# A change to a kernel

A Trainium2 kernel in raw Bass. Each change is traced through the code before it is run; then its result is given, and at the end why.

## The inputs

From the reference program:

~~~python
kernel_name = 'mk_flamingo_gated_d2_seqx_r8_3d45a7'
~~~

The reference program's inputs, by name, type and shape:

~~~text
x: float32 [8, 128, 512]
ctx_4096: float32 [8, 128, 512]
mask_1x1xSxS2_ff0: float32 [1, 1, 128, 128]
g_xattn: float32 [2]
g_ffn: float32 [2]
L0_ffn_W_base: float32 [512, 512]
L0_ffn_b_base: float32 [512]
L0_ffn_W_gate: float32 [8, 512]
L0_ffn_A: float32 [8, 16, 512]
L0_ffn_B: float32 [8, 512, 16]
L1_xattn_Wq: float32 [4096, 512]
L1_xattn_Wk: float32 [1024, 512]
L1_xattn_Wv: float32 [1024, 512]
L1_xattn_Wo: float32 [512, 4096]
L1_xattn_q_norm_w: float32 [128]
L1_xattn_k_norm_w: float32 [128]
L1_ffn_lora_A: float32 [8, 16, 512]
L1_ffn_lora_B: float32 [8, 512, 16]
L1_ffn_W: float32 [512, 512]
L1_ffn_bias: float32 [512]
L1_ffn_lora_weights: float32 [8]
~~~

## The kernel

This version passes the check below. Parts that the changes do not touch are left out, as marked.

~~~python
from contextlib import ExitStack
import concourse.bass as bass
from concourse import mybir
F32 = mybir.dt.float32
F32R = mybir.dt.float32r
ALU = mybir.AluOpType
ACT = mybir.ActivationFunctionType
AX = mybir.AxisListType
P = 128
B = 8
D = 512
CH = D // P
G = 8
HG = 4
# ... lines 15 to 18 left out
BL = P // 32
# ... lines 20 to 26 stand in the diff
        return
    eng.wait_ge(sem, value)
    if hold and not isinstance(value, int):
        eng.nop(nofuse=True)
def cols(start, n):
    return slice(start, start + n) if isinstance(start, int) else bass.ds(start, n)
def flamingo_kernel(nc, x, ctx_n, ctx_t, mask, gates, dft_d, wbase_d, wag_d, bb_d, bcat_d,
                    wq_d, wkv_d, wo_d, qn_d, kn_d, lA_d, lB_d, lw_d, w1_d, b1_d, out):
    N = G * B
# ... lines 36 to 42 stand in the diff
        def sem(name):
            return top.enter_context(nc.semaphore(name))
        def sb(name, shape, dt=F32):
            return top.enter_context(nc.sbuf_tensor(name, shape, dt))
        pair = [top.enter_context(nc.psum_tensor(f"pair{i}", [P, 1024], F32)) for i in range(4)]
        bank = [pair[i // 2][:, i % 2 * 512:(i % 2 + 1) * 512] for i in range(8)]
# ... lines 49 to 57 stand in the diff
            bcat, bb = early("bcat", [P, D]), early("bb", [P, D])
            wlagn, wT = early("wlagn", [P, CH, P]), early("wT", [P, D])
            nx, ctxt = early("nx", [P, D]), early("ctxt", [P, CH, P])
            ctxn = early("ctxn", [P, 2, D])
            n1, n2T = early("n1", [P, D]), early("n2T", [P, D])
        wo_raw = sb("wo_raw", [P, HG, D])
# ... lines 64 to 79 left out
        cT_lo = sb("cT_lo", [P, CH, B * P], F32R)
# ... lines 81 to 86 stand in the diff
        qksq = sb("qksq", [P, HG + 1, P])
# ... lines 88 to 113 left out
        dft = sb("dft", [P, N_DFT, P])
# ... lines 115 to 141 left out
        g_stat = sb("g_stat", [P, 6])
# ... lines 143 to 153 stand in the diff
            return wi_bank if b < B - 1 else route_bank
        s_bank = bank[0].rearrange("p (i t) -> p i t", i=BL)
        o_bank, y_bank = bank[6], bank[7]
# ... lines 157 to 178 left out
        ld_c = [sem(f"a_ctx_loaded{i}") for i in range(2)]
        ld_ct = sem("a_ctx_turned_loaded")
        ld_dft = [sem(f"a_dft_loaded{i}") for i in range(2)]
        ld_w = [sem(f"a_weights_loaded{i}") for i in range(4)]
        consts = sem("a_consts")
# ... lines 184 to 188 left out
        f_root = sem("a_f_root")
# ... lines 190 to 196 stand in the diff
        lag9 = sem("a_ninth_steps")
# ... lines 198 to 203 left out
        o_prod = sem("a_out_products")
        o_sum = sem("a_out_sums")
# ... lines 206 to 221 left out
        g_root = sem("a_g_root")
        g_norm = sem("a_g_norm")
# ... lines 224 to 243 left out
        qkv_done = sem("c_qkv")
# ... lines 245 to 289 left out
        H = P // 2
        def xb(b):
            return xres[:, b * D:(b + 1) * D]
        def has(b):
            return 0 <= b < B
        def on(n):
            return 0 <= n < N
        def batch(n, first):
            return n - first if 0 <= n - first < B else None
        def chunk(n, first):
# ... lines 300 to 318 stand in the diff
            @block.sync
            def _(sp):
                def load_batches(i):
                    a, z = CUTS[i], CUTS[i + 1]
# ... lines 323 to 337 stand in the diff
                load_turned_ctx(0)
# ... lines 339 to 351 left out
                for b in range(3, B):
                    if b > 3:
                        load_ctx(b)
# ... lines 355 to 360 stand in the diff
                    sp.wait_ge(wkv_l, 2 * g)
# ... lines 362 to 396 left out
                for n in range(-1, N + 1):
# ... lines 398 to 415 stand in the diff
                            load_wo(g + 1, h)
                    if n == (G - 2) * B + WKV_AT + 1:
# ... lines 418 to 435 left out
            def _(pool):
                pool.memset(prod1[:, 0:P], 0.0).then_inc(zeros, 1)
                pool.memset(neghalf[:], -0.5).then_inc(consts, 1)
# ... lines 439 to 445 stand in the diff
                    pool.wait_ge(root, 3 * n + 1)
# ... lines 447 to 449 left out
                    pool.tensor_scalar(sc[:, 1:2], mv[:, 0:1], sc[:, 0:1], -1.0, ALU.mult,
                                       ALU.mult).then_inc(root, 1)
# ... lines 452 to 455 left out
                def g_scale(b):
                    scale_and_shift(g_stats, g_root, g_norm, g_mv, g_sc, b)
                def low_turned_ctx(b):
                    here = slice(b * P, (b + 1) * P)
                    pool.wait_ge(ct_hi, b + 1)
                    pool.tensor_tensor(cT_lo[:, :, here], ctxt[:], cT_hi[:, :, here].bitcast(F32),
                                       ALU.subtract).then_inc(ct_lo, 1)
                def low_rows(b):
                    here = slice(b * P, (b + 1) * P)
                    pool.wait_ge(g_hi, b + 1)
                    pool.tensor_tensor(nT_lo[:, :, here], turned_rows(b).rearrange("p (c t) -> p c t", c=CH),
                                       nT_hi[:, :, here].bitcast(F32), ALU.subtract).then_inc(g_lo, 1)
                def add_bias(b):
# ... lines 469 to 471 left out
                    pool.tensor_tensor(xb(b), xb(b), bb[:], ALU.add).then_inc(h_bias, 1)
                def lag_weights(b):
                    pool.wait_ge(picked, PICK * b + 4)
                    pool.tensor_tensor(wlagn[:], wlag[:], wrec[:].unsqueeze(2).broadcast_to([P, CH, P]),
                                       ALU.mult).then_inc(w_norm, 1)
                def sums(b):
# ... lines 478 to 484 stand in the diff
                        w = slice(i * D, (i + 1) * D)
                        pool.tensor_tensor(wkv_lo[g % 2][:, w], wkv_raw[:, w], wkv_hi[g % 2][:, w].bitcast(F32),
                                           ALU.subtract).then_inc(wkv_l, 1)
                def low_wq(g, c):
# ... lines 489 to 494 left out
                    pool.tensor_tensor(wq_lo[k], wq_raw[:, c, :], wq_hi[k].bitcast(F32),
                                       ALU.subtract).then_inc(wq_l, 1)
                def low_wo(g, h):
# ... lines 498 to 503 left out
                def norm_probs(n):
                    need(pool, recip, n + 1)
                    pool.tensor_tensor(prob[:], prob[:], erec[:].unsqueeze(2).broadcast_to([P, BL, P]),
                                       ALU.mult).then_inc(normed, 1)
                def inverse_norms(n):
                    need(pool, qk_ss, n + 1)
                    pool.tensor_scalar(qkse[:], qkss[:], P * RMS_EPS, None, ALU.add).then_inc(qk_eps, 1)
                    need(pool, qk_eps, n + 1)
                    need(pool, qk_nat, n)
                    pool.tensor_tensor(qkr[:], qkse[:], neghalf[:, 0:HG + 1], ALU.pow).then_inc(qk_root, 1)
# ... lines 514 to 528 left out
                def a_slot(b):
# ... lines 530 to 544 left out
                    if has(b - 3):
                        low_rows(b - 3)
                    if has(b - 2):
                        g_scale(b - 2)
# ... lines 549 to 584 stand in the diff
                def last_slot(n):
                    if n == N - 3:
                        norm_probs(n - 1)
# ... lines 588 to 623 left out
                low_rows(5)
                g_scale(6)
                add_bias(7)
# ... lines 627 to 633 stand in the diff
                    act.wait_ge(root, 3 * b + 3)
                    act.activation(dst, xb(b), ACT.Identity, bias=sc[:, 1:2], scale=sc[:, 0:1]).then_inc(done, 1)
                def high_turned_ctx(b):
# ... lines 637 to 652 stand in the diff
                    act.wait_ge(top_neg, b + 1)
                    act.wait_ge(picked, PICK * b + 2)
                    for j in range(CH):
                        act.activation(corr_bank[:, j * P:(j + 1) * P], corr_bank[:, j * P:(j + 1) * P], ACT.Exp,
                                       bias=ntop[:, j:j + 1]).then_inc(e_lag, 1)
                def copy_lags(b):
                    act.wait_ge(w_trans, b + 1)
                    act.activation(wT[:], wi_bank, ACT.Copy).then_inc(w_copied, 1)
                def copy_rows(b):
                    act.wait_ge(h_trans, b + 1)
                    act.activation(n1T[:].rearrange("p c t -> p (c t)"), h_bank, ACT.Copy).then_inc(h_copied, 1)
                def route_exponents(b):
                    act.wait_ge(h_step, ROUTE * b + 2)
                    act.activation(two[:, 0:2], lg8[:, 0:2], ACT.Copy).then_inc(h_exp, 1)
                    act.activation(nlg[:], lg8[:, 0:1], ACT.Copy, scale=-1.0).then_inc(h_exp, 1)
# ... lines 668 to 672 left out
                def high_rows(b):
# ... lines 674 to 679 left out
                def high_wkv(g):
                    act.wait_ge(ld_wkv, 16 * g + 16)
                    need(act, qkv_done, B * (g - 1))
                    if g == 1:
                        act.wait_ge(f_out, B)
                    act.activation(wkv_hi[g % 2][:], wkv_raw[:], ACT.Copy).then_inc(wkv_h, 1)
                def high_wq(g, c):
                    act.wait_ge(ld_wq[c], 16 * g + 16)
                    need(act, qkv_done, B * (g - 1))
                    if g == 1 and c == 0:
                        act.wait_ge(h_out, B)
                    act.activation(wq_hi[g % 2 * CH + c], wq_raw[:, c, :], ACT.Copy).then_inc(wq_h, 1)
                def high_wo(g, h):
# ... lines 693 to 700 left out
                def high_out(n):
                    need(act, o_done, n + 1)
                    need(act, y_done, n)
                    act.activation(oT_hi[:], o_bank, ACT.Copy).then_inc(o_h, 1)
                def high_probs(n):
                    act.wait_ge(p_in[n % 2], landed(n))
                    need(act, o_done, n)
                    act.activation(pT_hi[:], pTf[:], ACT.Copy).then_inc(p_h, 1)
                def exponents(n):
# ... lines 710 to 715 left out
                def squares(n):
                    need(act, qkv_done, n + 1)
                    need(act, qk_ss, n)
                    act.activation(qksq[:], qk_bank(n), ACT.Square).then_inc(qk_sq, 1)
                def scale_keys(n):
                    act.wait_ge(qk_in[n % 2], landed(n))
                    need(act, s_done, n)
                    act.activation(kT[:].rearrange("p (i y) -> p i y", i=BL), qkT[n % 2][:, :, HG, :], ACT.Copy,
                                   scale=wqk[:]).then_inc(k_h, 1)
                def high_v(n):
                    need(act, qkv_done, n + 1)
                    need(act, o_done, n - 3)
                    if n >= 3:
                        act.wait_ge(qk_nat, n + 1)
                    act.activation(v_hi[:, n % RING, :], v_bank(n), ACT.Copy).then_inc(v_h, 1)
                def high_batch(b):
                    act.wait_ge(turned, b + 1)
                    act.activation(tT_hi[:, :, b * P:(b + 1) * P], t_bank.rearrange("p (c t) -> p c t", c=CH),
                                   ACT.Copy).then_inc(t_h, 1)
                def high_weights(c):
                    act.wait_ge(we_sum, c + 1)
                    act.wait_ge(qkv_done, N - 4)
                    act.activation(we_hi[:, c, :], w1[:, c, :], ACT.Copy).then_inc(we_h, 1)
                def a_slot(b):
                    if has(b - 3):
                        high_rows(b - 3)
                    if has(b - 2):
                        copy_hw(b - 2)
# ... lines 744 to 752 stand in the diff
                        for c in (2 * b - 6, 2 * b - 5):
                            high_wq(0, c)
# ... lines 755 to 766 left out
                    if b == 0:
                        high_turned_ctx(0)
# ... lines 769 to 822 stand in the diff
                        scale_keys(n)
                        high_probs(n - 2)
                        high_v(n + 1)
# ... lines 826 to 855 left out
# ... lines 856 to 863 stand in the diff
# ... lines 864 to 889 left out
                scale_keys(0)
# ... lines 891 to 897 stand in the diff
# ... lines 898 to 900 left out
                def q_transform(b):
# ... lines 902 to 914 stand in the diff
# ... lines 915 to 920 left out
                def turn_hw(b):
                    pe.wait_ge(h_step, ROUTE * (b + 1))
                    pe.wait_ge(h_copied, b + 1)
                    pe.transpose(h_bank[:, 0:P], hw[:], dft[:, IDENT, :]).then_inc(hw_trans, 1)
                def inverse(b):
                    pe.wait_ge(o_sum, 2 * b + 2)
                    pe.matmul(wr_bank, dft[:, O_INV1, :], op[0][:], start=True, stop=False)
                    pe.matmul(wr_bank, dft[:, O_INV2, :], op[2][:], start=False, stop=True).then_inc(f_out, 1)
                def base_products(b, chunks=range(CH)):
                    need(pe, h_added, b)
                    for c in chunks:
                        pe.matmul(base_bank, n1T[:, c, :], wbase[:, c, :], start=(c == 0), stop=False)
# ... lines 933 to 963 left out
                def turn_out(b):
# ... lines 965 to 974 left out
                def scores(n):
# ... lines 976 to 978 left out
                    if n == 0:
                        pe.wait_ge(f_added, B)
                        pe.wait_ge(o_prod, 4 * B)
# ... lines 982 to 985 left out
                def project_q(n, chunks):
# ... lines 987 to 993 stand in the diff
# ... lines 994 to 1001 left out
                def project_kv(n):
                    g, even, here = n // B, n // B % 2, at(n)
                    need(pe, qk_nat, last_in_buf(n))
# ... lines 1005 to 1011 stand in the diff
# ... lines 1012 to 1020 left out
                def project_qkv(n):
                    project_q(n, range(CH))
                    project_kv(n).then_inc(qkv_done, 1)
                def project_out(n):
# ... lines 1025 to 1039 left out
                def probs_v(n):
# ... lines 1041 to 1080 left out
                def a_slot(b):
# ... lines 1082 to 1089 left out
                    turn_lags(b)
# ... lines 1091 to 1097 stand in the diff
                    if has(b - 1):
                        turn_rows(b - 1)
# ... lines 1100 to 1137 stand in the diff
                        project_qkv(n + 2)
                        turn_batch(0)
                        scores(n)
# ... lines 1141 to 1169 left out
                pe.wait_ge(zeros, 1)
# ... lines 1171 to 1188 stand in the diff
                inverse(6)
                base_products(5)
                project_q(0, (1, 2))
# ... lines 1192 to 1195 left out
                project_q(0, (3,)).then_inc(qkv_done, 1)
# ... lines 1197 to 1203 left out
                project_q(1, range(CH))
                turn_rows(7)
# ... lines 1206 to 1217 stand in the diff
                    spread(b, stat, done)
# ... lines 1219 to 1234 left out
                    f_last(b)
# ... lines 1236 to 1243 stand in the diff
                        t = dve.max(top8[:, j, :], corr_bank[:, j * P:(j + 1) * P])
# ... lines 1245 to 1265 left out
                def add_lagged(b):
                    dve.wait_ge(f_out, b + 1)
                    dve.scalar_tensor_tensor(xb(b), wr_bank, gate[:, 0:1], xb(b), ALU.mult, ALU.add).then_inc(f_added, 1)
                    dve.wait_ge(f_added, b + 1)
                    statistics(b, h_stat, h_mv, h_stats, h_root)
                def add_routed(b):
                    dve.wait_ge(h_out, b + 1)
                    dve.wait_ge(h_bias, b + 1)
                    dve.scalar_tensor_tensor(xb(b), base_bank, gate[:, 1:2], xb(b), ALU.mult, ALU.add).then_inc(h_added, 1)
# ... lines 1275 to 1289 stand in the diff
                    dve.tensor_copy(lg[:, 0:E], route_bank[:, ER:ER + E]).then_inc(h_step, 1)
                    dve.wait_ge(h_step, n + 1)
                    dve.max(lg8[:], lg[:, 0:E]).then_inc(h_step, 1)
                def route_last(b):
# ... lines 1294 to 1303 left out
                    dve.scalar_tensor_tensor(hw[:].rearrange("p (e r) -> p e r", e=E),
                                             route_bank[:, 0:ER].rearrange("p (e r) -> p e r", e=E), rrec[:],
                                             rw[:].unsqueeze(2).broadcast_to([P, E, R]), ALU.mult,
                                             ALU.mult).then_inc(h_step, 1)
# ... lines 1308 to 1310 left out
                def add_out(n):
# ... lines 1312 to 1324 left out
                def mask_and_max(n):
# ... lines 1326 to 1331 left out
                def low_probs(n):
                    need(dve, p_h, n + 1)
                    dve.tensor_tensor(pT_lo[:], pTf[:], pT_hi[:].bitcast(F32), ALU.subtract).then_inc(p_l, 1)
                def turn_probs(n):
                    need(dve, normed, n + 1)
                    if n > 0:
                        dve.wait_ge(p_out[(n - 1) % 2], BL * landed(n - 1))
                    dve.transpose(p_blocks[:].rearrange("p (j i y) -> p i j y", j=BL, i=BL),
                                  prob[:].rearrange("p i (j z) -> p i j z", j=BL)).then_inc(p_turned, 1)
                def low_out(n):
                    need(dve, o_h, n + 1)
                    dve.tensor_tensor(oT_lo[:], o_bank, oT_hi[:].bitcast(F32), ALU.subtract).then_inc(o_l, 1)
                def reciprocals(n):
                    need(dve, exped, n + 1)
                    need(dve, normed, n)
                    dve.reciprocal(erec[:], esum[:]).then_inc(recip, 1)
                def sum_squares(n):
                    need(dve, qk_sq, n + 1)
                    need(dve, qk_eps, n)
                    dve.tensor_reduce(qkss[:], qksq[:], AX.X, ALU.add).then_inc(qk_ss, 1)
                def low_v(n):
                    need(dve, v_h, n + 1)
                    dve.tensor_tensor(v_lo[:, n % RING, :], v_bank(n), v_hi[:, n % RING, :].bitcast(F32),
                                      ALU.subtract).then_inc(v_l, 1)
                def scale_qk(n):
                    need(dve, qk_root, n + 1)
                    need(dve, qk_turned, n)
                    dve.tensor_tensor(qkn[:], qk_bank(n), qkr[:].unsqueeze(2).broadcast_to([P, HG + 1, P]),
                                      ALU.mult).then_inc(qk_nat, 1)
                def turn_qk(n):
# ... lines 1362 to 1392 left out
                def a_slot(b):
# ... lines 1394 to 1410 left out
                    if has(b - 1):
                        route_first(b - 1)
                    if b >= 2 and has(b + 2):
# ... lines 1414 to 1461 stand in the diff
                        dve.tensor_scalar(coef[:], lw[:], 2.0, None, ALU.mult).then_inc(coefd, 1)
                        dve.wait_ge(coefd, 1)
                        dve.tensor_scalar(lBc, lBc, coef[:], None, ALU.mult).then_inc(coefd, 1)
                    if n == STAT:
                        norm_batch(0)
                def last_slot(n):
                    if n == N - 3:
# ... lines 1469 to 1477 left out
                        dve.tensor_scalar(bg, bg, gate[:, 3:4], None, ALU.mult).then_inc(coefd, 1)
# ... lines 1479 to 1548 left out
                dve.tensor_scalar(wqk[:], wqk[:], norm_w[:, 1:2], None, ALU.mult).then_inc(wqk_done, 1)
# ... lines 1550 to 1561 left out
                turn_qk(1)
                sum_squares(2)
                dve.wait_ge(ld_mask, 16)
# ... lines 1565 to 1587 stand in the diff
    import concourse.bacc as bacc
    from concourse.bass_utils import run_bass_kernel_spmd
    a = {k: np.asarray(v) for k, v in inputs.items()}
# ... lines 1591 to 1631 left out
~~~

## The check

Each version is built for the chip and then run in the instruction-level simulator with its race detector on. The run must end, and the outputs must be finite and agree with the reference within bounds. A version can fail by a data race, a semaphore race, a deadlock, NaN or inf, wrong values, a read of memory that it has not written, or a refusal by the build. The simulator fills memory that was never written with NaN and refuses most reads of bytes that still belong to an earlier tile.

## Change 1, to the kernel above

~~~diff
--- before.py
+++ after.py
@@ -20,7 +20,7 @@
 NEG = -(2.0 ** 127)
 LN_EPS = 1e-5
 RMS_EPS = 1e-5
-(K_FWD, V_RE, V_IM, W_RE, W_IM, C_INV1, C_INV2, O_INV1, O_INV2, IDENT) = range(10)
+(Q_FWD, K_FWD, V_ODD, W_RE, W_IM, C_INV1, C_INV2, O_INV1, O_INV2, IDENT) = range(10)
 N_DFT = 10
 def need(eng, sem, value, hold=False):
     if isinstance(value, int) and value <= 0:
@@ -36,7 +36,6 @@
     RING = 4
     WKV_AT, WO_AT = 0, 3
     WQ_AT = {1: (0,), 2: (1,), 4: (2,), 5: (3,)}
-    FIRST_WQ_AT = {4: (0, 1), 5: (2, 3)}
     FOLD = N - B
     STAT = N - B + 4
     with ExitStack() as top:
@@ -49,9 +48,9 @@
         with ExitStack() as first:
             def early(name, shape):
                 return first.enter_context(nc.sbuf_tensor(name, shape, F32))
-            kfa = early("kfa", [P, 2, D])
+            spec0 = early("spec0", [P, 2, D])
             prod1, prod2 = (early(f"prod{i}", [P, D]) for i in range(2))
-            kfb = early("kfb", [P, 4, D])
+            spec1, spec2 = (early(f"spec{i}", [P, 2, D]) for i in (1, 2))
             rest8, rest9, n1T, wlag = (early(n, [P, CH, P]) for n in ("rest8", "rest9", "n1T", "wlag"))
             op = [early(f"op{i}", [P, D]) for i in range(4)]
             wbase = early("wbase", [P, CH, D])
@@ -81,6 +80,7 @@
         gate = sb("gate", [P, 4])
         ident = sb("ident", [P, P])
         neghalf = sb("neghalf", [P, 8])
+        turn_sign = sb("turn_sign", [P, 1])
         wq_raw = sb("wq_raw", [P, CH, D])
         wkv_raw = sb("wkv_raw", [P, CH * 2 * P])
         norm_w = sb("norm_w", [P, 2])
@@ -143,11 +143,13 @@
         g_mv = sb("g_mv", [P, 2])
         g_sc = sb("g_sc", [P, 2])
         n2 = sb("n2", [P, D])
-        wr_bank, wi_bank, k_banks, corr_bank = bank[0], bank[1], (bank[3], bank[2]), bank[4]
+        wr_bank, wi_bank, k_bank, odd_bank, corr_bank = bank[0], bank[1], bank[3], bank[2], bank[4]
         h_bank, base_bank, route_bank = bank[5], bank[6], bank[7]
         eg = route_bank[:, ER + 2 * E:ER + 3 * E]
         def turned_rows(b):
             return n2T[:] if b < B - 1 else dft[:, W_IM:W_IM + CH, :].rearrange("p m t -> p (m t)")
+        def spec(b):
+            return (spec0, spec1, spec2)[b % 3]
         def q_spectrum(b):
             return base_bank if b == 1 else corr_bank
         def n2_bank(b):
@@ -190,7 +192,9 @@
         f_norm = sem("a_f_norm")
         q_fwd = sem("a_q_transformed")
         k_fwd = sem("a_ctx_transformed")
+        s_fwd = sem("a_ctx_odd_transformed")
         k_copied = sem("a_ctx_dfts_copied")
+        s_copied = sem("a_ctx_odd_copied")
         c_prod = sem("a_corr_products")
         corr = sem("a_corr_ready")
         picked = sem("a_lag_steps")
@@ -300,19 +304,11 @@
             return n - first if 0 <= n - first < CH else None
         def at(n):
             return slice(n % B * P, (n % B + 1) * P)
-        def slots(first_slot, slot, last_slot):
-            for n in range(1, 4):
-                first_slot(n)
-            for n in range(4, N - 3):
+        def slots(slot, last_slot):
+            for n in range(1, N - 3):
                 slot(n)
             for n in range(N - 3, N + 3):
                 last_slot(n)
-        def wkv_at(n):
-            return on(n) and on(n + B) and n == (3 if n < B else n // B * B + WKV_AT)
-        def wq_at(n):
-            if not on(n) or not on(n + B):
-                return ()
-            return (FIRST_WQ_AT if n < B else WQ_AT).get(n % B, ())
         def landed(n):
             return 16 * (n // 2 + 1)
         with nc.Block() as block:
@@ -323,15 +319,16 @@
                     sp.dma_start(xres[:, a * D:z * D].rearrange("p (b d) -> p b d", d=D),
                                  x[a:z].rearrange("b p d -> p b d")).then_inc(ld_x[i], 16)
                 def load_ctx(b):
-                    need(sp, k_fwd, 3 * (b - 1))
+                    need(sp, k_fwd, b - 1)
+                    need(sp, s_fwd, b - 1)
                     sp.dma_start(ctxn[:, b % 2, :], ctx_n[b]).then_inc(ld_c[b % 2], 16)
                 def load_turned_ctx(b):
                     need(sp, ct_lo, b)
                     sp.dma_start(ctxt[:].rearrange("p c t -> p (c t)"), ctx_t[b]).then_inc(ld_ct, 16)
                 load_batches(0)
-                sp.dma_start(dft[:, 0:V_IM + 1, :], dft_d[:, 0:V_IM + 1, :]).then_inc(ld_dft[0], 16)
+                sp.dma_start(dft[:, 0:V_ODD + 1, :], dft_d[:, 0:V_ODD + 1, :]).then_inc(ld_dft[0], 16)
                 load_ctx(0)
-                sp.dma_start(dft[:, V_IM + 1:N_DFT, :], dft_d[:, V_IM + 1:N_DFT, :]).then_inc(ld_dft[1], 16)
+                sp.dma_start(dft[:, V_ODD + 1:N_DFT, :], dft_d[:, V_ODD + 1:N_DFT, :]).then_inc(ld_dft[1], 16)
                 load_batches(1)
                 load_ctx(1)
                 sp.dma_start(gates_in[:], gates[:]).then_inc(ld_g, 16)
@@ -355,6 +352,7 @@
                     load_turned_ctx(b - 1)
                 load_turned_ctx(B - 1)
                 sp.wait_ge(corr, B)
+                sp.wait_ge(o_prod, 4 * (B - 1))
                 for h in range(HG):
                     sp.dma_start(wo_raw[:, h, :], wo_d[h]).then_inc(ld_wo[h], 16)
                 def load_wkv(g):
@@ -398,18 +396,18 @@
                     g, b = n // B, n % B
                     if on(n + 1):
                         write_qk(n + 1)
-                    if on(n + 1) and n in (2, N - 2):
+                    if on(n + 1) and (n < 2 or n == N - 2):
                         read_qk(n + 1)
                     if on(n - 1):
                         write_probs(n - 1)
-                    if on(n + 1) and n not in (2, N - 2):
+                    if on(n + 1) and 2 <= n < N - 2:
                         read_qk(n + 1)
                     if on(n - 1):
                         read_probs(n - 1)
                     if n > 0 and g + 2 < G:
-                        if wkv_at(n - 1):
+                        if b == WKV_AT + 1:
                             load_wkv(g + 2)
-                        for c in wq_at(n - 1):
+                        for c in WQ_AT.get(b - 1, ()):
                             load_wq(g + 2, c)
                     if n > 0 and g + 1 < G and b == WO_AT + 1:
                         for h in range(HG):
@@ -439,7 +437,9 @@
                 pool.memset(ninth[:], NEG).then_inc(consts, 1)
                 pool.memset(lg[:], NEG).then_inc(consts, 1)
                 pool.memset(two[:], NEG).then_inc(consts, 1)
-                pool.wait_ge(consts, 4)
+                pool.memset(turn_sign[:], -1.0).then_inc(consts, 1)
+                pool.wait_ge(consts, 5)
+                pool.memset(turn_sign[0:1, :], 1.0).then_inc(consts, 1)
                 def scale_and_shift(stats, root, norm, mv, sc, n):
                     pool.wait_ge(stats, 2 * n + 2)
                     pool.tensor_scalar(mv[:, 1:2], mv[:, 1:2], LN_EPS, None, ALU.add).then_inc(root, 1)
@@ -478,7 +478,7 @@
                     pool.wait_ge(o_prod, 4 * b + 2)
                     pool.tensor_tensor(op[0][:], op[0][:], op[1][:], ALU.add).then_inc(o_sum, 1)
                     pool.wait_ge(o_prod, 4 * b + 4)
-                    pool.tensor_tensor(op[2][:], op[2][:], op[3][:], ALU.subtract).then_inc(o_sum, 1)
+                    pool.tensor_tensor(op[2][:], op[2][:], op[3][:], ALU.add).then_inc(o_sum, 1)
                 def low_wkv(g, halves=(0, 1)):
                     pool.wait_ge(wkv_h, g + 1)
                     for i in halves:
@@ -549,36 +549,32 @@
                     sums(b)
                     if b > 0 and has(b + 2):
                         f_scale(b + 2)
-                def first_slot(n):
-                    norm_probs(n - 1)
-                    if n == 1:
-                        low_wo(0, 0)
-                        inverse_norms(3)
-                        low_wo(0, 1)
-                    elif n == 2:
-                        g_scale(B - 1)
-                        low_wo(0, 2)
-                        inverse_norms(4)
-                        low_wo(0, 3)
-                    else:
-                        low_rows(B - 1)
-                        inverse_norms(5)
-                        low_wkv(1)
                 def slot(n):
                     g = n // B
-                    norm_probs(n - 1)
+                    following = on(n) and on(n + B)
+                    if on(n - 1):
+                        norm_probs(n - 1)
                     if n == STAT:
                         d_scale(0)
-                    if wkv_at(n):
+                    if n == 1 or following and n % B == WKV_AT:
                         low_wkv(g + 1)
-                    for c in wq_at(n):
-                        low_wq(g + 1, c)
-                    if n > B and n % B == WO_AT:
+                    if following:
+                        for c in WQ_AT.get(n % B, ()):
+                            low_wq(g + 1, c)
+                    if n == 1:
+                        g_scale(B - 1)
+                    if n == 3:
+                        low_rows(B - 1)
+                    if on(n) and n > B and n % B == WO_AT:
                         for h in range(1, HG):
                             low_wo(g, h)
-                    inverse_norms(n + 2)
-                    if n > B and n % B == WO_AT - 1:
+                    if on(n + 2):
+                        inverse_norms(n + 2)
+                    if on(n) and n > B and n % B == WO_AT - 1:
                         low_wo(g, 0)
+                    if n == 2:
+                        for h in range(HG):
+                            low_wo(0, h)
                     c = chunk(n, FOLD + 2)
                     if c is not None:
                         low_weights(c)
@@ -627,7 +623,7 @@
                 inverse_norms(1)
                 low_rows(6)
                 inverse_norms(2)
-                slots(first_slot, slot, last_slot)
+                slots(slot, last_slot)
             @block.scalar
             def _(act):
                 def normalise(dst, b, sc, root, done):
@@ -637,16 +633,17 @@
                     act.wait_ge(ld_ct, 16 * b + 16)
                     act.activation(cT_hi[:, :, b * P:(b + 1) * P], ctxt[:], ACT.Copy).then_inc(ct_hi, 1)
                 def copy_spectrum(b):
-                    need(act, c_prod, 2 * b)
-                    act.wait_ge(k_fwd, 3 * b + 1)
-                    act.activation(kfa[:, 0, :], k_banks[0], ACT.Copy).then_inc(k_copied, 1)
+                    need(act, o_prod, 4 * (b - 2))
+                    act.wait_ge(k_fwd, b + 1)
+                    act.activation(spec(b)[:, 0, :], k_bank, ACT.Copy).then_inc(k_copied, 1)
                 def copy_swapped(b):
-                    act.activation(kfa[0:H, 1, :], k_banks[0][H:P, :], ACT.Copy).then_inc(k_copied, 1)
-                    act.activation(kfa[H:P, 1, :], k_banks[0][0:H, :], ACT.Copy).then_inc(k_copied, 1)
-                def copy_quarter(b, i):
-                    need(act, o_prod, 4 * (b - 1))
-                    act.wait_ge(k_fwd, 3 * b + 2 + i)
-                    act.activation(kfb[:, b % 2 * 2 + i, :], k_banks[1 - i], ACT.Copy).then_inc(k_copied, 1)
+                    act.activation(spec(b)[0:H, 1, :], k_bank[H:P, :], ACT.Copy).then_inc(k_copied, 1)
+                    act.activation(spec(b)[H:P, 1, :], k_bank[0:H, :], ACT.Copy).then_inc(k_copied, 1)
+                def copy_odd(b):
+                    act.wait_ge(c_prod, 2 * b + 2)
+                    act.wait_ge(s_fwd, b + 1)
+                    act.activation(spec(b)[H:P, 0, :], odd_bank[H:P, :], ACT.Copy).then_inc(s_copied, 1)
+                    act.activation(spec(b)[H:P, 1, :], odd_bank[0:H, :], ACT.Copy).then_inc(s_copied, 1)
                 def lag_exponents(b):
                     act.wait_ge(picked, PICK * b + 1)
                     act.activation(ntop[:], top8[:, :, 0], ACT.Copy, scale=-1.0).then_inc(top_neg, 1)
@@ -744,9 +741,6 @@
                     if b >= 2:
                         act.wait_ge(q_fwd, b + 1)
                         normalise(nx[:], b + 1, f_sc, f_root, f_norm)
-                    if b == 0:
-                        copy_quarter(1, 0)
-                        copy_quarter(1, 1)
                     if b == 2:
                         high_wkv(0)
                     if b in (3, 4):
@@ -769,54 +763,44 @@
                         normalise(nx[:], 2, f_sc, f_root, f_norm)
                     if b > 0:
                         high_turned_ctx(b + 1)
+                    copy_odd(b + 1)
                     lag_exponents(b + 1)
                     if b == 0:
                         high_turned_ctx(1)
-                    if has(b + 2):
-                        copy_quarter(b + 2, 0)
-                        copy_quarter(b + 2, 1)
-                def first_slot(n):
-                    if n == 1:
-                        scale_keys(1)
-                        squares(3)
+                def slot(n):
+                    g, b, c = n // B, n % B, chunk(n, FOLD + 2)
+                    following = on(n) and on(n + B)
+                    if on(n - 3):
+                        high_out(n - 3)
+                    if on(n) and n > B and b == WO_AT:
+                        for h in range(1, HG):
+                            high_wo(g, h)
+                    if on(n):
+                        scale_keys(n)
+                    if on(n - 2):
+                        high_probs(n - 2)
+                    if n >= 2 and on(n + 1):
+                        high_v(n + 1)
+                    if n == 2:
                         for h in range(HG):
                             high_wo(0, h)
-                        exponents(1)
-                    elif n == 2:
-                        scale_keys(2)
-                        high_v(3)
-                        squares(4)
-                        high_probs(0)
-                        normalise(n2[:], B - 1, g_sc, g_root, g_norm)
-                        high_out(0)
-                        scale_keys(3)
-                        high_rows(B - 1)
-                        exponents(2)
-                    else:
-                        high_probs(1)
-                        high_v(4)
-                        high_wkv(1)
-                        squares(5)
-                        exponents(3)
-                def slot(n):
-                    g, b, c = n // B, n % B, chunk(n, FOLD + 2)
-                    high_out(n - 3)
-                    if n > B and b == WO_AT:
-                        for h in range(1, HG):
-                            high_wo(g, h)
-                    scale_keys(n)
-                    high_probs(n - 2)
-                    high_v(n + 1)
-                    if wkv_at(n):
+                    if following and b == WKV_AT:
                         high_wkv(g + 1)
-                    for k in wq_at(n):
-                        high_wq(g + 1, k)
+                    if following:
+                        for k in WQ_AT.get(b, ()):
+                            high_wq(g + 1, k)
                     if c is not None:
                         high_weights(c)
-                    squares(n + 2)
-                    if n > B and b == WO_AT - 1:
+                    if on(n + 2):
+                        squares(n + 2)
+                    if n == 1:
+                        normalise(n2[:], B - 1, g_sc, g_root, g_norm)
+                    if on(n) and n > B and b == WO_AT - 1:
                         high_wo(g, 0)
-                    exponents(n)
+                    if on(n):
+                        exponents(n)
+                    if n == 2:
+                        high_rows(B - 1)
                 def last_slot(n):
                     if n == N - 3:
                         high_out(n - 3)
@@ -856,8 +840,7 @@
                 normalise(nx[:], 0, f_sc, f_root, f_norm)
                 copy_spectrum(0)
                 copy_swapped(0)
-                copy_quarter(0, 0)
-                copy_quarter(0, 1)
+                copy_odd(0)
                 act.wait_ge(q_fwd, 1)
                 normalise(nx[:], 1, f_sc, f_root, f_norm)
                 act.wait_ge(ld_g, 16)
@@ -891,7 +874,8 @@
                 squares(2)
                 high_v(2)
                 exponents(0)
-                slots(first_slot, slot, last_slot)
+                high_wkv(1)
+                slots(slot, last_slot)
             @block.tensor
             def _(pe):
                 def three_pass(out, l_hi, l_lo, r_hi, r_lo, start, stop):
@@ -902,13 +886,14 @@
                     pe.wait_ge(f_norm, b + 1)
                     if b >= 2:
                         pe.wait_ge(picked, PICK * b - 1)
-                    pe.matmul(q_spectrum(b), dft[:, K_FWD, :], nx[:], start=True, stop=True).then_inc(q_fwd, 1)
-                def ctx_transform(b, i):
-                    if i == 0:
-                        pe.wait_ge(ld_c[b % 2], 16 * (b // 2) + 16)
-                    need(pe, k_copied, (5 * b, 5 * b - 1, 5 * b + 3)[i])
-                    pe.matmul(k_banks[i % 2], dft[:, K_FWD + i, :], ctxn[:, b % 2, :], start=True,
-                              stop=True).then_inc(k_fwd, 1)
+                    pe.matmul(q_spectrum(b), dft[:, Q_FWD, :], nx[:], start=True, stop=True).then_inc(q_fwd, 1)
+                def ctx_transform(b):
+                    pe.wait_ge(ld_c[b % 2], 16 * (b // 2) + 16)
+                    need(pe, k_copied, 3 * b)
+                    pe.matmul(k_bank, dft[:, K_FWD, :], ctxn[:, b % 2, :], start=True, stop=True).then_inc(k_fwd, 1)
+                def ctx_odd(b):
+                    need(pe, s_copied, 2 * b)
+                    pe.matmul(odd_bank, dft[:, V_ODD, :], ctxn[:, b % 2, :], start=True, stop=True).then_inc(s_fwd, 1)
                 def correlation(b):
                     pe.wait_ge(c_prod, 2 * b + 2)
                     if b == 1:
@@ -987,7 +972,7 @@
                     g, even, here = n // B, n // B % 2, at(n)
                     need(pe, qk_nat, last_in_buf(n))
                     if n == 0:
-                        pe.wait_ge(k_copied, 5 * B)
+                        pe.wait_ge(s_copied, 2 * B)
                     if n == 3:
                         pe.wait_ge(picked, PICK * B - 1)
                     if n < B:
@@ -1005,7 +990,7 @@
                     need(pe, v_h, last_in_buf(n))
                     need(pe, v_l, last_in_buf(n))
                     if n == 0:
-                        pe.wait_ge(k_copied, 5 * B)
+                        pe.wait_ge(k_copied, 3 * B)
                     if n == 3:
                         pe.wait_ge(hw_copied, B)
                     if n < B:
@@ -1091,7 +1076,7 @@
                     if has(b - 2):
                         routed_product(b - 2)
                     if b < 2:
-                        ctx_transform(b + 2, 0)
+                        ctx_transform(b + 2)
                     lag_transforms(b)
                     if b == 0:
                         correlation(1)
@@ -1100,38 +1085,32 @@
                     if b == B - 2:
                         project_kv(0)
                     if b >= 2 and has(b + 2):
-                        ctx_transform(b + 2, 0)
+                        ctx_transform(b + 2)
                     if has(b - 1):
                         router(b - 1)
                     if b > 0:
                         correlation(b + 1)
-                    if has(b + 2):
-                        ctx_transform(b + 2, 1)
+                    ctx_odd(b + 1)
+                    if has(b - 2):
+                        turn_out(b - 2)
                     if b == B - 2:
                         project_q(0, (0,))
-                    if has(b - 2):
-                        turn_out(b - 2)
-                    if has(b + 2):
-                        ctx_transform(b + 2, 2)
-                def first_slot(n):
+                def slot(n):
+                    if on(n - 3):
+                        probs_v(n - 3)
                     if n == 1:
+                        base_products(B - 1, (2, 3))
                         routed_product(B - 1)
-                    project_q(n + 2, range(CH))
-                    if n == 3:
-                        probs_v(0)
-                    project_kv(n + 2).then_inc(qkv_done, 1)
-                    if n == 3:
-                        turn_out(B - 1)
-                    scores(n)
-                    if n == 3:
-                        project_out(0)
-                def slot(n):
-                    probs_v(n - 3)
-                    project_qkv(n + 2)
-                    scores(n)
+                    if on(n + 2):
+                        project_qkv(n + 2)
+                    if on(n):
+                        scores(n)
                     if chunk(n, FOLD) is not None:
                         fold(chunk(n, FOLD), n)
-                    project_out(n - 3)
+                    if n == 2:
+                        turn_out(B - 1)
+                    if on(n - 3):
+                        project_out(n - 3)
                 def last_slot(n):
                     if n == N - 3:
                         probs_v(n - 3)
@@ -1171,18 +1150,15 @@
                 for i in range(WARM):
                     pe.matmul(h_bank[:, 0:P], prod1[:, 0:P], prod1[:, 0:P], start=True, stop=True)
                 pe.wait_ge(ld_dft[0], 16)
-                ctx_transform(0, 0)
+                ctx_transform(0)
                 q_transform(0)
-                ctx_transform(0, 1)
+                ctx_odd(0)
                 pe.wait_ge(ld_dft[1], 16)
-                ctx_transform(0, 2)
+                ctx_transform(1)
                 correlation(0)
-                ctx_transform(1, 0)
-                ctx_transform(1, 1)
                 q_transform(1)
                 for i in range(8):
                     pe.matmul(h_bank[:, 0:P], dft[:, IDENT, :], dft[:, IDENT, :], start=True, stop=True)
-                ctx_transform(1, 2)
                 for b in range(B - 1):
                     a_slot(b)
                 turn_hw(5)
@@ -1206,12 +1182,12 @@
                 project_kv(1).then_inc(qkv_done, 1)
                 router(7)
                 turn_out(6)
-                base_products(7)
+                base_products(7, (0, 1))
                 project_q(2, range(CH))
                 turn_hw(7)
                 project_kv(2).then_inc(qkv_done, 1)
                 scores(0)
-                slots(first_slot, slot, last_slot)
+                slots(slot, last_slot)
             @block.vector
             def _(dve):
                 def statistics(b, stat, mv, done, root):
@@ -1236,8 +1212,8 @@
                 def corr_product(b, i):
                     if i == 0:
                         dve.wait_ge(q_fwd, b + 1)
-                        dve.wait_ge(k_copied, 5 * b + 3)
-                    dve.tensor_tensor((prod1, prod2)[i][:], q_spectrum(b), kfa[:, i, :], ALU.mult).then_inc(c_prod, 1)
+                        dve.wait_ge(k_copied, 3 * b + 3)
+                    dve.tensor_tensor((prod1, prod2)[i][:], q_spectrum(b), spec(b)[:, i, :], ALU.mult).then_inc(c_prod, 1)
                 def pick_lags(b):
                     dve.wait_ge(corr, b + 1)
                     for j in range(CH):
@@ -1275,15 +1251,18 @@
                     dve.wait_ge(h_added, b + 1)
                     statistics(b, g_stat, g_mv, g_stats, g_root)
                 def out_products(b):
-                    k = b % 2 * 2
-                    dve.wait_ge(k_copied, 5 * b + 5)
+                    re, im = (spec(b)[:, i, :] for i in range(2))
+                    dve.wait_ge(s_copied, 2 * b + 2)
+                    if b == 0:
+                        dve.wait_ge(consts, 6)
                     need(dve, f_out, b)
                     dve.wait_ge(w_fwd, 2 * b + 1)
-                    dve.tensor_tensor(op[0][:], wr_bank, kfb[:, k, :], ALU.mult).then_inc(o_prod, 1)
+                    dve.tensor_tensor(op[0][:], wr_bank, re, ALU.mult).then_inc(o_prod, 1)
                     dve.wait_ge(w_fwd, 2 * b + 2)
-                    dve.tensor_tensor(op[1][:], wi_bank, kfb[:, k + 1, :], ALU.mult).then_inc(o_prod, 1)
-                    dve.tensor_tensor(op[2][:], wr_bank, kfb[:, k + 1, :], ALU.mult).then_inc(o_prod, 1)
-                    dve.tensor_tensor(op[3][:], wi_bank, kfb[:, k, :], ALU.mult).then_inc(o_prod, 1)
+                    dve.tensor_tensor(op[1][:], wi_bank, im, ALU.mult).then_inc(o_prod, 1)
+                    dve.tensor_tensor(op[2][:], wr_bank, im, ALU.mult).then_inc(o_prod, 1)
+                    dve.scalar_tensor_tensor(op[3][:], wi_bank, turn_sign[:], re, ALU.mult,
+                                             ALU.mult).then_inc(o_prod, 1)
                 def route_first(b):
                     n = ROUTE * b
                     dve.wait_ge(h_low, b + 1)
@@ -1414,48 +1393,35 @@
                         f_last(b + 2)
                     if has(b - 1):
                         route_last(b - 1)
-                def first_slot(n):
-                    reciprocals(n - 1)
-                    if n == 1:
-                        turn_probs(0)
-                        sum_squares(3)
-                        mask_and_max(1)
-                        scale_qk(3)
-                        turn_qk(3)
-                        add_routed(B - 1)
-                    elif n == 2:
-                        sum_squares(4)
-                        low_probs(0)
-                        turn_probs(1)
-                        low_v(3)
-                        mask_and_max(2)
-                        low_out(0)
-                        scale_qk(4)
-                        turn_qk(4)
-                    else:
-                        turn_probs(2)
-                        low_v(4)
-                        low_probs(1)
-                        sum_squares(5)
-                        mask_and_max(3)
-                        scale_qk(5)
-                        turn_qk(5)
                 def slot(n):
                     c = chunk(n, FOLD)
-                    reciprocals(n - 1)
-                    add_out(n - 4)
-                    low_out(n - 3)
-                    turn_probs(n - 1)
-                    low_v(n + 1)
-                    low_probs(n - 2)
+                    if on(n - 1):
+                        reciprocals(n - 1)
+                    if n == 1:
+                        turn_qk(2)
+                    if on(n - 4):
+                        add_out(n - 4)
+                    if on(n - 3):
+                        low_out(n - 3)
+                    if on(n - 1):
+                        turn_probs(n - 1)
+                    if n >= 2 and on(n + 1):
+                        low_v(n + 1)
+                    if on(n - 2):
+                        low_probs(n - 2)
+                    if n == 1:
+                        add_routed(B - 1)
                     if c is not None:
                         dve.wait_ge(ld_d[3], 16)
                         dve.wait_ge(folded, c + 1)
                         dve.tensor_tensor(w1[:, c, :], fold_bank, w1[:, c, :], ALU.add).then_inc(we_sum, 1)
-                    sum_squares(n + 2)
-                    mask_and_max(n)
-                    scale_qk(n + 2)
-                    turn_qk(n + 2)
+                    if on(n + 2):
+                        sum_squares(n + 2)
+                    if on(n):
+                        mask_and_max(n)
+                    if on(n + 2):
+                        scale_qk(n + 2)
+                        turn_qk(n + 2)
                     if n == FOLD - 1:
                         dve.wait_ge(ld_d[1], 16)
                         dve.wait_ge(ld_d[2], 16)
@@ -1565,23 +1531,26 @@
                 mask_and_max(0)
                 low_v(2)
                 scale_qk(2)
-                turn_qk(2)
-                slots(first_slot, slot, last_slot)
+                slots(slot, last_slot)
 def dft_constants():
     import numpy as np
+    h = P // 2
     t = np.arange(P)
-    f = np.concatenate([np.arange(0, P // 2 + 1), np.arange(1, P // 2)])
-    is_im = (np.arange(P) > P // 2)[:, None]
-    ph = 2 * np.pi * np.outer(f, t) / P
-    fwd = np.where(is_im, -np.sin(ph), np.cos(ph))
-    weight = np.where((f == 0) | (f == P // 2), 1.0, 2.0)[:, None]
-    inv1 = weight * np.cos(ph) / P
-    inv2 = np.where(is_im, -1, 1) * weight * np.sin(ph) / P
-    theta = 2 * np.pi * (4 * np.arange(P) + 1) / (4 * P)
-    w = np.exp(-1j * np.outer(theta, t))
-    v = w.copy()
-    v[:, P - 1] += np.exp(-1j * np.outer(theta, np.arange(P, 2 * P))).sum(1)
-    m = [fwd.T, v.real.T, v.imag.T, w.real.T, w.imag.T, inv1, inv2, w.real / P, w.imag / P, np.eye(P)]
+    even, odd = (t % 2 == 0) * 1.0, (t % 2 == 1) * 1.0
+    ph = 2 * np.pi * np.outer(np.arange(1, h), t) / P
+    ps = np.pi * np.outer(2 * np.arange(h) + 1, t) / P
+    q = np.concatenate([[even], np.cos(ph), [odd], -np.sin(ph)])
+    k = q.copy()
+    k[:, P - 1] += q.sum(1)
+    v = np.concatenate([-np.sin(ps), np.cos(ps)])
+    v[:, P - 1] -= v.sum(1)
+    w_re = np.concatenate([[even], np.cos(ph), np.cos(ps)])
+    w_im = np.concatenate([[odd], -np.sin(ph), -np.sin(ps)])
+    inv1 = np.concatenate([[2 * even], 2 * np.cos(ph), [2 * even], 2 * np.cos(ph)]) / P
+    inv2 = np.concatenate([[2 * odd], 2 * np.sin(ph), [2 * odd], -2 * np.sin(ph)]) / P
+    out1 = np.concatenate([[even], np.cos(ph), np.cos(ps)]) / P
+    out2 = np.concatenate([[odd], -np.sin(ph), -np.sin(ps)]) / P
+    m = [q.T, k.T, v.T, w_re.T, w_im.T, inv1, inv2, out1, out2, np.eye(P)]
     return np.ascontiguousarray(np.stack(m, axis=1).astype(np.float32))
 def kernel(**inputs):
     import numpy as np
~~~

### Trace

1. The diff in order.
- The DFT names become Q_FWD, K_FWD, V_ODD, with N_DFT still 10. FIRST_WQ_AT goes.
- kfa/kfb become spec0, spec1, spec2. turn_sign `[P,1]` is new. k_banks becomes k_bank (bank 3) and odd_bank (bank 2).
- Semaphores s_fwd and s_copied are added. `slots` now takes two functions.
- SP: load_ctx waits on both transforms, wo_raw also waits on o_prod, and read_qk moves.
- Pool: turn_sign memsets, the second sum becomes an add, and a merged slot.
- ACT: copy_quarter becomes copy_odd, high_wkv(1) comes before the slots, and a merged slot.
- PE: ctx_transform/ctx_odd, project waits, base_products(7) split, turn_out(7) moved.
- DVE: products read spec, and turn_qk(2) moves into slot 1.
- Host: new DFT matrices.

2. Space. Old kfa+kfb is 2D+4D = 6D per partition; the new layout is 3 x 2D = 6D. turn_sign adds 4 bytes before padding. Growth is negligible, and the early regions after spec2 keep their places.

3. Correlation arithmetic. q rows are 0 = even sum E, 1..63 = cos, 64 = odd sum O, 65..127 = -sin. prod1 holds qre·kre and qim·kim, row 0 being EE' and row 64 OO'. inv1 gives 2·even/P for both, and an even lag needs (X0+Xpi)/P = 2(EE'+OO')/P, so it agrees. prod2 holds EO' and OE' with 2·odd/P. The other rows are +2sin and -2sin, the same signs as the old `where(is_im, -1, 1)`.

4. Question: K_FWD now contains padding, `k[:, P - 1] += q.sum(1)`. Does that spoil the correlation? A cosine or sine over a full period sums to 0, so only rows 0 and 64 gain 64·ctx[127] each. That is a constant signal added to the context, hence the same constant at every lag. Top-8 selection does not move, and the exponent subtracts the top value (`bias=ntop`). The constant is comparable in size to the correlations, so rounding grows only mildly.

5. Output arithmetic. Length 256 splits into even frequencies (k_bank) and odd ones (angle pi(2j+1)/P). Repeated-tail padding at t+P has basis factor +1 for even and -1 for odd frequencies, which matches `+= q.sum` and `-= v.sum`. odd_bank[0:H] is -sin (imaginary) and goes to spec[H:P,1]; odd_bank[H:P] is cos and goes to spec[H:P,0]. spec[0:H] keeps even real and imaginary parts. The product is conj(W)V: op0+op1, and wr·im - wi·re. Row 0 needs EO'+OE', and turn_sign is +1 there and -1 elsewhere, with Pool now adding. Inverse weights are 1/P, and 2/(2P) = 1/P. The largest t+lag is 254, so nothing wraps.

6. turn_sign. Pool increments consts for neghalf, ninth, lg, two, turn_sign: 5. It waits for 5, rewrites partition 0, and makes 6. DVE's `dve.wait_ge(consts, 6)` at b=0 covers every later read. The operands are one PSUM tensor, one SBUF tensor and a `[P,1]` scalar, all starting at partition 0. That respects the one-PSUM-input limit in the Trainium skill's PSUM page.

7. Is spec(b) reused too early? spec(3) overwrites batch 0. copy_spectrum(3) waits o_prod 4, which is out_products(0) complete; spec(7) waits 20, which is batch 4. copy_odd(b) overwrites the upper half after `c_prod, 2 * b + 2`, both correlation products of b. out_products(b) waits s_copied 2b+2, and its lower halves were covered by k_copied 3b+3.

8. Banks 2 and 3. ctx_transform(b) waits k_copied 3b; ctx_odd(b) waits s_copied 2b. Input slots: load_ctx(2) needs k_fwd 1 and s_fwd 1, so both readers of ctxn[0] are finished. PE slot b issues ctx_transform(b+2) before ctx_odd(b+1), but the load it depends on needs only ctx_odd(b), issued in the previous slot. At b=5, load 7 needs s_fwd 6 = ctx_odd(5) from slot 4. No cycle.

9. Prologue: ctx_transform(0), q_transform(0), ctx_odd(0), then ctx_transform(1) needing k_copied 3 from copy_swapped(0). copy_odd(0) needs c_prod 2, which needs q_fwd 1 and k_copied 3. At slot 6, project_q(0) waits s_copied 16: copy_odd(7) needs c_prod 16 and s_fwd 8. PE has already issued ctx_odd(7), and correlation(7) already required c_prod 16. project_kv(0) waits k_copied 24. The bank selection of project_q/kv is left out; splitting the waits fits q in bank 2 and kv in bank 3.

10. wo_raw takes the first 4D of the freed region: spec0, prod1, prod2. spec0 last serves batch 6, and `sp.wait_ge(o_prod, 4 * (B - 1))` = 28 covers it. corr 8 covers the prods. What lies over spec1/spec2 is in omitted lines. The visible gate is scores(0) waiting o_prod 32, and ACT's high_wo(0) in slot 2 follows scale_keys(1), which needs s_done 1.

11. The split base_products(7): chunks (0,1), then project 2, turn_hw(7), scores(0), then (2,3) in slot 1. scores(0) uses bank 0 and turn_hw bank 5. start is only for c==0, so the chain in bank 6 continues unless project 2 uses that bank. Its bank is not printed, but bank 6 was already live with routed_product(7) pending in the old code. Are n1T/wbase overwritten? high_wq(1,0) waits h_out 8, after the chunks. high_wo(0) comes after exponents(1), which depends on scores(1), issued after the chunks. high_wkv(1), now earlier, waits f_out 8, the last read of op; its exact address is omitted.

12. Slot 1. PE: base, routed, project 3, scores 1. DVE: recip 0, turn_qk 2, turn_probs 0, add_routed 7, sum_squares 3, mask 1, scale/turn 3. Pool: norm 0, low_wkv(1), low_wq(1,0), g_scale(7), inverse 3. ACT: scale_keys 1, high_wq(1,0), squares 3, normalise 7, exponents 1. g_scale(7) needs add_routed(7), which needs h_out 8 and turn_probs(0)'s normed 1, Pool's first action. sum_squares(3) needs squares(3), which needs project 3. Every arrow points back. The n2 overwrite follows turn_out(6), since scale_keys(1) waits for scores(0).

13. SP. n=-1, 0: write and read qk 0, 1. n=1: write_qk(2) (turn_qk(2), first group of DVE slot 1), read_qk(2), then probs 0. n=2: write_qk(3), write_probs(1), read_qk(3). ACT slot 2 needs read_qk(2) and read_probs(0), both from n=1. load_wkv(2) needs wkv_l 4 from Pool slot 1. None waits on its own successor.

14. Slots 2 and 3. turn_out(7) writes bank 7 after g_norm's chain, and high_rows(7) ends ACT slot 2. probs_v(0) writes bank 6 in PE slot 3, and add_routed(7) precedes turn_out(7) through g_stats. project_out(0) needs low_out(0), whose high_out(0) comes after high_rows(7) on ACT, so bank 7's reader is earlier. low_rows(7) is in Pool slot 3, before project 7 in PE slot 5. From n=4 the order equals the old slot, with wq chunks 2 and 3 at n=4, 5, before project 8 in slot 6.

15. Weighing. No fault follows from the printed lines. The riskiest new access is out_products/copy_odd sharing the rotating spec buffers, closed by `need(act, o_prod, 4 * (b - 2))` and `act.wait_ge(c_prod, 2 * b + 2)`. Residual doubt lies in omitted overlays over spec1 and n1T, which would show as a data race. The forecast is a pass.

Verdict before the run: it passes the check (chance of passing: 79 in 100).

### Result

The version passed the check.

## Why change 1 passed

A near version failed with a data race:

~~~text
RaceCondition: Single-core race (core 0)
WRITE(wo_raw) without proper synchronization with prior op READ(spec0) which is DVE instruction #251, but this WRITE is only synchronized with DVE instructions through #244. The current op is SDMA packets on HWDGE queue of SP (qSPDynamicHW) engines 0,1,2,3,4,5,6,7,8,9,10,11,12,13,14,15 (#33 on engine 0).
[cut]
~~~

From that version to this one:

~~~diff
--- before.py
+++ after.py
@@ -353,4 +353,5 @@
                 load_turned_ctx(B - 1)
                 sp.wait_ge(corr, B)
+                sp.wait_ge(o_prod, 4 * (B - 1))
                 for h in range(HG):
                     sp.dma_start(wo_raw[:, h, :], wo_d[h]).then_inc(ld_wo[h], 16)
~~~

The place most likely to break is the memory of `spec0`. `wo_raw` (`[P, HG, D]`, 4D) is laid over `spec0`, `prod1` and `prod2`. In the passing kernel that space held `kfa` and the two products. `kfa` was read only by `corr_product`, and PE reads the products for the correlation, so `sp.wait_ge(corr, B)` was enough; the output spectra sat apart in `kfb`.

Change 1 makes `out_products(b)` read `spec(b)`, and `b % 3` puts batches 0, 3 and 6 in `spec0`. The eighth correlation says nothing about `out_products(6)`. The added `sp.wait_ge(o_prod, 4 * (B - 1))` waits for 28, all four products of batches 0 to 6. Batch 7 reads `spec1`, outside `wo_raw`.

The near version lacks only this line. Its message reports the `WRITE(wo_raw)` from the SP queue against `READ(spec0)`, DVE #251, ordered only through #244. That read is likely one of `out_products(6)`; the message gives no batch.

The deciding rule comes from code and message: a DMA that reuses a buffer must be ordered after its last reader, here by a wait for a count that this reader raises.

On a chip. No chip run of this version is shown, and a pass in the simulator leaves that open.

The trace in hindsight. Step 10 decided it: it places `wo_raw` over `spec0`, finds batch 6 as the last user and recounts the wait as 28. 

Step 15 names the rotating `spec` buffers as riskiest, while the near version broke at the `wo_raw` load of step 10. Steps 9, 10 and 11 rested partly on left-out lines: the banks of the projections and what lies over `spec1`, `n1T` and the address of `wkv_hi`. The pass settles these for the simulator only. Step 4's remark that rounding grows mildly was an estimate; the pass shows values within bounds on these inputs.

To carry over. When a buffer gains a later reader, as `spec0` did once the output products shared it with the correlation, recheck every DMA into memory laid over it, and count the last batch that uses that slot against the semaphore value awaited.
